# A change to a kernel

A Trainium2 kernel in raw Bass for eight cores. Each change is traced through the code before it is run; then its result is given, and at the end why.

## The inputs

From the reference program:

~~~python
kernel_name = 'mk_decoder_preln_d4_seqx_r8_9e159d'
~~~

The reference program's inputs, by name, type and shape, before any split over the cores:

~~~text
x: float32 [8, 256, 128]
ctx_1024: float32 [8, 64, 128]
mask_1xSxS2_if1: int32 [1, 256, 64]
L0_attn_Wq: float32 [128, 128]
L0_attn_Wk: float32 [128, 128]
L0_attn_Wv: float32 [128, 128]
L0_attn_Wo: float32 [128, 128]
L0_attn_norm_w: float32 [16]
L0_xattn_Wq: float32 [128, 128]
L0_xattn_bq: float32 [128]
L0_xattn_Wk: float32 [128, 128]
L0_xattn_bk: float32 [128]
L0_xattn_Wv: float32 [128, 128]
L0_xattn_bv: float32 [128]
L0_xattn_Wo: float32 [128, 128]
L0_xattn_bo: float32 [128]
L0_ffn_weight: float32 [128, 128]
L0_ffn_bias: float32 [128]
L1_attn_W_kv: float32 [128, 32]
L1_attn_g_kv: float32 [32]
L1_attn_W_kdec: float32 [32, 128]
L1_attn_W_vdec: float32 [32, 128]
L1_attn_W_q: float32 [128, 64]
L1_attn_W_qdec: float32 [64, 128]
L1_attn_W_krope: float32 [128, 512]
L1_attn_W_qrope: float32 [64, 512]
L1_attn_W_o: float32 [128, 128]
L1_ffn_centroids: float32 [16, 128]
L1_ffn_expert_biases: float32 [16]
L1_ffn_Wr: float32 [16, 128, 128]
L1_ffn_br: float32 [16, 128]
L1_ffn_Ws: float32 [2, 128, 128]
L1_ffn_bs: float32 [2, 128]
L2_attn_q_proj_weight: float32 [128, 128]
L2_attn_k_proj_weight: float32 [128, 128]
L2_attn_v_proj_weight: float32 [128, 128]
L2_attn_o_proj_weight: float32 [128, 128]
L2_xattn_Wq: float32 [128, 128]
L2_xattn_bq: float32 [128]
L2_xattn_Wk: float32 [128, 128]
L2_xattn_bk: float32 [128]
L2_xattn_Wv: float32 [128, 128]
L2_xattn_bv: float32 [128]
L2_xattn_Wo: float32 [128, 128]
L2_xattn_bo: float32 [128]
L2_ffn_router_w: float32 [64, 128]
L2_ffn_e_bias: float32 [64]
L2_ffn_gate_w: float32 [64, 128, 64]
L2_ffn_up_w: float32 [64, 128, 64]
L2_ffn_down_w: float32 [64, 64, 128]
L2_ffn_sh_gate_w: float32 [128, 256]
L2_ffn_sh_up_w: float32 [128, 256]
L2_ffn_sh_down_w: float32 [256, 128]
L3_attn_wq: float32 [128, 128]
L3_attn_wk: float32 [128, 128]
L3_attn_wv: float32 [128, 128]
L3_attn_wo: float32 [128, 128]
L3_attn_norm1_w: float32 [128]
L3_attn_norm2_w: float32 [128]
L3_attn_w1: float32 [512, 128]
L3_attn_w2: float32 [128, 512]
L3_attn_w3: float32 [512, 128]
L3_xattn_Wq: float32 [128, 128]
L3_xattn_bq: float32 [128]
L3_xattn_Aq: float32 [16, 128]
L3_xattn_Bq: float32 [128, 16]
L3_xattn_Wf: float32 [256, 128]
L3_xattn_bf: float32 [256]
L3_xattn_Af: float32 [16, 128]
L3_xattn_Bf: float32 [256, 16]
L3_xattn_Wp: float32 [128, 128]
L3_xattn_bp: float32 [128]
L3_xattn_Ap: float32 [16, 128]
L3_xattn_Bp: float32 [128, 16]
L3_ffn_Wr: float32 [8, 128]
L3_ffn_W1: float32 [8, 512, 128]
L3_ffn_b1: float32 [8, 512]
L3_ffn_W2: float32 [8, 128, 512]
L3_ffn_b2: float32 [8, 128]
~~~

## The kernel

This version passes the check below. Parts that the changes do not touch are left out, as marked.

~~~python
from contextlib import ExitStack, contextmanager
import numpy as np
import concourse.bass as bass
from concourse import mybir
F32 = mybir.dt.float32
F32R = mybir.dt.float32r
BF16 = mybir.dt.bfloat16
I32 = mybir.dt.int32
ALU = mybir.AluOpType
ACT = mybir.ActivationFunctionType
X = mybir.AxisListType.X
ds = bass.ds
P = 128
ALL = 8
B = 1
S = 256
T = S // P
ALL_TILES = ALL * T
C = 64
# ... lines 20 to 23 left out
        self.eng, self.sem, self.turn, self.per_turn, self.n = eng, sem, turn, per_turn, 0
# ... lines 25 to 32 left out
def layer(nc, net, name):
    with ExitStack() as own:
        sems = []
        kept = own.pop_all()
        def sem(what):
            sems.append(kept.enter_context(nc.semaphore(f"{name}_{what}")))
            return sems[-1]
        def sb(what, shape, dtype=F32):
            return own.enter_context(nc.sbuf_tensor(f"{name}_{what}", shape, dtype))
# ... lines 42 to 48 left out
        net.retired = (sems, kept)
# ... lines 50 to 67 left out
def norm_scales(dve, net, sem, some=slice(0, T), before=0):
# ... lines 69 to 75 left out
    own.settle()
    inverse_root(own, v, net.rstd[:, some], net.norm_b[:, some])
    assert own.n == norm_steps(tiles)
def normalise(dve, net, b, h, ready, tiles=T):
    for t in range(tiles):
        n = b * tiles + t
        dve.tensor_scalar(h[:, t, :].unsqueeze(1), net.x[:, ds(n, 1), :], net.mean[:, ds(n, 1)], net.rstd[:, ds(n, 1)],
                          ALU.subtract, ALU.mult).then_inc(ready, 1)
def residual(own, net, b, y, tiles=T):
    dve = own.eng
    rows = net.x[:, ds(b * tiles, tiles), :]
    own.done(dve.tensor_tensor(rows, rows, y, ALU.add))
    own.settle()
# ... lines 89 to 94 stand in the diff
    pool.tensor_copy(net.ident_bf, net.ident).then_inc(made, 1)
    for wide, field, times in ((net.late_keys, "late_keys", 4), (net.early_queries, "early_queries", 4),
                               (net.late_context, "late_context", 8), (net.early_rows, "early_rows", 2)):
        n = consts[field].shape[1]
        pool.tensor_copy(wide[:].rearrange("p (g s) -> p g s", s=n),
                         consts[field].unsqueeze(1).to_broadcast([P, times, n])).then_inc(made, 1)
    pool.memset(net.ones_bf[:], 1.0).then_inc(made, 1)
    pool.memset(net.mparts[:], 0.0).then_inc(made, 1)
    pool.memset(net.v1[:], 0.0).then_inc(made, 1)
    pool.wait_ge(made, 8)
    pool.memset(net.v1[:, :, :, D8:D8 + 1], 1.0).then_inc(made, 1)
    pool.tensor_copy(net.of_head[:], consts["of_head"].unsqueeze(2).to_broadcast([P, 16, P])).then_inc(made, 1)
    pool.tensor_copy(net.of_pair[:].rearrange("p g (j c) -> p (g j) c", j=2),
                     consts["of_head"].unsqueeze(2).to_broadcast([P, 16, C])).then_inc(made, 1)
def linear_attention(nc, net):
# ... lines 110 to 113 left out
    w = net.weights["L0_attn"]
    ident, tril_kq = net.ident, net.tril_kq
    ps = net.psum
    with layer(nc, net, "l0a") as (sem, sb):
        h, hT = sb("h", [P, 2, T, P]), sb("hT", [P, S])
        nmr = sb("nmr", [P, ALL_TILES])
        Wo = sb("Wo", [P, P])
        q, kz, k0 = sb("q", [P, 2, S]), sb("kz", [P, 2, 2, S]), sb("k0", [P, 2, P])
        v1 = sb("v1", [P, 2, T, H, 32])
        state = sb("state", [P, H, 32])
        sT = sb("sT", [P, T, H, P])
        oT = sb("oT", [P, G * S])
        ROWS = DUO * T * H
# ... lines 127 to 132 stand in the diff
        state_psum, state_ready, s_psum, s_ready = sem("state_psum"), sem("state_ready"), sem("s_psum"), sem("s_ready")
        o_psum, oT_ready, oTT_psum, raw_ready = sem("o_psum"), sem("oT_ready"), sem("oTT_psum"), sem("raw_ready")
        squared, on_ready, onT_psum, onT_ready, y_psum = sem("squared"), sem("on_ready"), sem("onT_psum"), sem("onT_ready"), sem("y_psum")
        rms_step, tail_step = sem("rms_step"), sem("tail_step")
        rms_steps, tail_steps = 3 + ROOT_STEPS, 1 + DUO * T
        V_READS, KQ_READS = 2, 3
        def scores(t):
            return ps[:, 0:4, t * 2 * P:(t + 1) * 2 * P].rearrange("p a (c s) -> p a c s", c=2)
        def lane(i):
            return slice(32 * i, 32 * i + 32)
        o_ps, oTT_ps, onT_ps, y_ps = ps[:, 4, :], ps[:, 5, :], ps[:, 5, :], ps[:, 5, :]
        kq_ps, state_ps = ps[:, 6, :], ps[:, 6, 0:H * E1]
        hT_ps, kv_ps = ps[:, 7, 0:S], ps[:, 7, 0:3 * P]
# ... lines 146 to 151 stand in the diff
                pool.memset(v1[:, :, :, :, D:E1], 1.0).then_inc(cleared, 1)
                make_constants(pool, net, made)
                for b in range(ALL):
                    duo = b // DUO
                    rows = slice(b % DUO * T * H, (b % DUO + 1) * T * H)
                    pool.wait_ge(raw_ready, b + 1)
                    if duo > 1:
                        pool.wait_ge(rms_step, rms_steps * (duo - 1))
                    pool.tensor_tensor(sq[:, duo % 2, rows], raw[:, duo % 2, rows], raw[:, duo % 2, rows], ALU.mult).then_inc(squared, 1)
                    if b % DUO == DUO - 1:
                        pool.wait_ge(rms_step, rms_steps * (duo + 1))
                        pool.wait_ge(onT_psum, duo)
# ... lines 164 to 169 stand in the diff
                    pe.wait_ge(kq_ready, KQ_READS * (b + 1))
                    pe.wait_ge(kv_ready, V_READS * (b + 1))
                    pe.matmul(state_ps.rearrange("p (h e) -> p h e", e=E1), k0[:, b % 2], v1[:, b % 2, 0, :, 0:E1],
                              start=True, stop=True).then_inc(state_psum, 1)
                def diagonal_turn(b):
                    pe.wait_ge(s_ready, T * b)
                    for t in range(T):
                        tokens = slice(t * P, (t + 1) * P)
                        for c in range(2):
                            for i in range(4):
                                last = pe.matmul(ps[:, i, (2 * t + c) * P:(2 * t + c + 1) * P], kz[lane(i), b % 2, c, tokens], q[lane(i), b % 2, tokens],
                                                 start=True, stop=True)
                    last.then_inc(s_psum, 1)
# ... lines 183 to 353 left out
def self_attention(nc, net, name, Projections, finish, finish_steps, before=None):
# ... lines 355 to 357 left out
    ps = net.psum
    with layer(nc, net, name) as (sem, sb):
# ... lines 360 to 411 left out
        with nc.Block(no_gpsimd_drain=True) as block:
            @block.gpsimd
            def _(pool):
                if prep.expands:
                    prep.pool_clear(pool)
                pool.memset(kT[:], 0.0).then_inc(cleared, 1)
                pool.memset(v1[:], 0.0).then_inc(cleared, 1)
                pool.memset(mparts[:], 0.0).then_inc(cleared, 1)
                pool.wait_ge(cleared, 3)
                pool.memset(v1[:, :, :, D8:D8 + 1], 1.0).then_inc(cleared, 1)
                for b in range(B):
                    if prep.expands:
                        prep.pool_add(pool, b)
                    pool.wait_ge(prep.v_taken, b + 1)
                    pool.wait_ge(o_psum, b)
                    pool.wait_ge(cleared, 4)
                    pool.tensor_tensor(v1[:, :, :, 0:D8], prep.v[:].rearrange("p (t h d) -> p t h d", t=T, h=H16),
# ... lines 429 to 434 stand in the diff
                        for part in prep.pe_expand:
                            part(pe, b)
                def operand_turn(b):
                    pe.wait_ge(prep.tok_ready, prep.TOK_PARTS * (b + 1))
                    for i in range(n_chunks):
                        n, g0, pairs = chunk(i)
                        out = slot(i).rearrange("p a c -> p (a c)").bitcast(dt)
                        if i >= SLOTS:
                            for half in operands:
                                pe.wait_ge(half, i - SLOTS + 1)
                        for g in range(pairs):
                            for t in range(T):
                                pair = prep.tok[:, n, t * H16 + 2 * (g0 + g):t * H16 + 2 * (g0 + g) + 2, :]
# ... lines 448 to 538 left out
                def columns_turn(b):
                    pe.wait_ge(on_ready, b + 1)
                    for t in range(T):
                        last = pe.transpose(onT_ps[:, t * P:(t + 1) * P],
                                            o[:, t * H16:(t + 1) * H16, :].rearrange("p h d -> p (h d)"), ident)
                    last.then_inc(onT_psum, 1)
                def final_turn(b):
                    pe.wait_ge(onT_ready, b + 1)
                    for t in range(T):
                        last = pe.matmul(y_ps[:, t * P:(t + 1) * P], onT[:, t * P:(t + 1) * P], w["Wo"], start=True, stop=True)
                    last.then_inc(y_psum, 1)
                prep.pe_input(pe, 0)
                prep.pe_project(pe, 0)
# ... lines 552 to 557 stand in the diff
                    act.wait_ge(mT_psum, b + 1)
                    act.copy(mT[:], mT_ps).then_inc(mT_ready, 1)
                    for i in range(6):
                        act.wait_ge(s2_psum, 6 * b + i + 1)
                        if i < 4:
                            out, shape = pT0[:, 4 * i:4 * i + 4, :], 2
                        else:
                            out, shape = pT1[:, 8 * (i - 4):8 * (i - 4) + 8, :], 4
                        act.activation(out, slot(i).rearrange("p a (h s) -> p (a h) s", h=shape), ACT.Exp,
                                       scale=prep.scale).then_inc(s2_read, 1)
                        if prep.expands and i == EXPAND_AT[0] and not (isinstance(b, int) and b == B - 1):
                            prep.act_expand(act, b + 1)
                def output_turn(b):
# ... lines 571 to 619 left out
def head_attention(nc, net, name, rows, pair_rope=False):
# ... lines 621 to 625 left out
    ps = net.psum
    A, Z = ps[:, 0:4, :], ps[:, 4:8, :]
    with layer(nc, net, name) as (sem, sb):
# ... lines 629 to 656 left out
        rows_ps = (ps[:, 3, :], ps[:, 2, :])
        cols_ps, y_ps = (ps[:, 5, 0:P], ps[:, 4, 0:P]), (ps[:, 7, 0:P], ps[:, 6, 0:P])
        def lane(i):
            return slice(32 * i, 32 * i + 32)
        with nc.Block(no_gpsimd_drain=True) as block:
            @block.gpsimd
            def _(pool):
                pool.wait_ge(q_ready, 1)
                pool.tensor_tensor(qz[:], qT[:].unsqueeze(1).to_broadcast([P, 4, S]), of_lane.unsqueeze(2).to_broadcast([P, 4, S]),
                                   ALU.mult).then_inc(qz_ready, 1)
                if pair_rope:
                    for t in range(T):
                        pool.tensor_scalar(net.y[:, t, :], net.x[:, t, :], net.mean[:, t:t + 1], net.rstd[:, t:t + 1],
# ... lines 670 to 675 stand in the diff
                            pe.matmul(ps[:, bank + i, :], ident_bf, net.late_keys[:], start=True, stop=False)
                    for i in range(4):
                        last = pe.matmul(ps[:, bank + i, :], qT[lane(i), queries], kz[lane(i), :, keys], start=not masked, stop=True)
                    last.then_inc(s1_psum, 1)
                def maxima(t):
                    for c in range(4):
                        last = pe.transpose(mT_ps[:, c * P:(c + 1) * P], mparts[:, t, c * P:(c + 1) * P], ident_bf)
                    last.then_inc(mT_psum, 1)
                def exponents(bank, t, keys, masked):
                    queries = slice(t * P, (t + 1) * P)
                    if masked:
                        for i in range(4):
                            pe.matmul(ps[:, bank + i, :], ident_bf, net.early_queries[:], start=True, stop=False)
                    for i in range(4):
                        pe.matmul(ps[:, bank + i, :], kT[lane(i), keys], qz[lane(i), :, queries], start=not masked, stop=False)
                    pe.wait_ge(mz_ready, 2 - t)
                    for i in range(4):
                        last = pe.matmul(ps[:, bank + i, :], ones_bf[lane(i), :], mz[lane(i), t, :], start=False, stop=True)
# ... lines 694 to 746 left out
                pe.wait_ge(m_step, 9)
                pe.wait_ge(s2_read, 2)
                maxima(0)
                pe.wait_ge(mz_ready, 2)
                exponents(4, 0, NARROW, True)
                pe.wait_ge(s2_read, 4)
                outputs(1, ((0, 0), (1, 1)))
                pe.wait_ge(s2_read, 6)
                outputs(0, ((2, 0),))
                rows_turn(1)
                rows_turn(0)
                columns_turn(1)
# ... lines 759 to 764 stand in the diff
                    act.wait_ge(net.loaded[name], 16)
                    act.activation(W[:].rearrange("p n d -> p (n d)"), w["projections"], ACT.Copy, scale=w["norm1_w"]).then_inc(scaled, 1)
                act.wait_ge(hT_psum, 1)
                act.copy(hT[:], hT_ps).then_inc(hT_ready, 1)
                if not pair_rope:
                    act.wait_ge(k_psum, 1)
                    act.copy(kT[:], k_ps[:, 0:S]).then_inc(k_ready, 1)
                act.wait_ge(k_ready, 1)
                for c in range(3 if pair_rope else 2):
                    act.activation(kz[:, c, :], kT[:], ACT.Copy, scale=of_lane[:, c:c + 1]).then_inc(kz_ready, 1)
                act.wait_ge(v_psum, 1)
                act.copy(v1[:, :, :, 0:D8], v_ps.rearrange("p (t h d) -> p t h d", t=T, h=H16)).then_inc(v_ready, 1)
                act.wait_ge(mT_psum, 1)
                act.copy(mz[:, 1, :], mT_ps).then_inc(mz_ready, 1)
                for i in range(6):
                    act.wait_ge(s2_psum, i + 1)
                    bank = (4, 0, 4)[i // 2] + 2 * (i % 2)
                    act.activation(p[:, i // 2, 8 * (i % 2):8 * (i % 2) + 8, :],
                                   ps[:, bank:bank + 2, :].rearrange("p a (h s) -> p (a h) s", s=P), ACT.Exp, scale=scale).then_inc(s2_read, 1)
# ... lines 784 to 791 left out
            def _(dve):
# ... lines 793 to 818 left out
                def maxima(n, bank):
                    dve.wait_ge(s1_psum, n + 1)
                    dve.tensor_reduce(nmax[:, n, :], ps[:, bank:bank + 4, :].rearrange("p a (h s) -> p (a h) s", s=P), X, ALU.max,
# ... lines 822 to 877 left out
def residual_biased(own, net, b, y, bias, tiles=T):
# ... lines 879 to 886 left out
def cross_attention(nc, net, name):
# ... lines 888 to 892 left out
    ps = net.psum
    with layer(nc, net, name) as (sem, sb):
# ... lines 895 to 927 left out
        with nc.Block(no_gpsimd_drain=True) as block:
            @block.gpsimd
            def _(pool):
# ... lines 931 to 945 left out
                    for j in range(2):
                        pool.wait_ge(vb_ready, 2 * b + j)
                        pool.wait_ge(kb_ready, b + 1)
                        rows = slice(C * j, C * j + C)
                        pool.tensor_copy(vb[rows, :, D8 * j:D8 * j + D8],
                                         v[rows, ds(b, 1), :].rearrange("p a (g j d) -> p (a g) j d", j=2, d=D8)[:, :, j, :]).then_inc(vb_ready, 1)
                def second_keys_turn(b):
                    pool.wait_ge(s2_psum, 2 * b)
                    pool.wait_ge(vb_ready, 2 * b)
                    spread_keys(b, kb2, kb2_ready, 1)
                pool.wait_ge(cleared, 4)
                pool.wait_ge(k_ready, 1)
                pool.wait_ge(v_ready, B)
# ... lines 959 to 964 stand in the diff
                        pe.matmul(ps[:, 0, n * P:(n + 1) * P], w[left], w[right], start=True, stop=True).then_inc(low_psum, 1)
                    pe.wait_ge(low_ready, 4)
                pe.matmul(ps[:, 1, 0:B * C], W["Wk"], net.ctxT[:, 0:B * C], start=True, stop=True).then_inc(k_psum, 1)
                for b in range(B):
                    if b >= 2:
                        pe.wait_ge(v_ready, b - 1)
                    pe.matmul(ps[:, 3 + b % 2, 0:P], net.ctxT2[:, b, :], W["Wv"], start=True, stop=True).then_inc(v_psum, 1)
                def input_turn(b):
                    pe.wait_ge(h_ready, T * (b + 1))
                    for t in range(T):
                        last = pe.transpose(hT_ps[:, t * P:(t + 1) * P], h[:, t, :], ident)
                    last.then_inc(hT_psum, 1)
# ... lines 977 to 1023 left out
                            last = pe.transpose(oTT_ps[:, (2 * t + a) * P:(2 * t + a + 1) * P], oT[:, a, t * P:(t + 1) * P], ident)
                    last.then_inc(oTT_psum, 1)
                def columns_turn(b):
                    pe.wait_ge(on_ready, b + 1)
                    pe.wait_ge(tail_step, final_steps * b)
                    for t in range(T):
                        last = pe.transpose(onT_ps[:, t * P:(t + 1) * P],
                                            o[:, t * PAIRS:(t + 1) * PAIRS, :, :].rearrange("p g j d -> p (g j d)"), ident)
                    last.then_inc(onT_psum, 1)
                def final_turn(b):
                    pe.wait_ge(onT_ready, b + 1)
                    for t in range(T):
                        last = pe.matmul(y_ps[:, t * P:(t + 1) * P], onT[:, t * P:(t + 1) * P], W["Wo"], start=True, stop=True)
# ... lines 1037 to 1042 stand in the diff
                act.wait_ge(k_psum, 1)
                act.activation(kT[:], ps[:, 1, 0:B * C], ACT.Identity, bias=w["bk"]).then_inc(k_ready, 1)
                def input_turn(b):
                    act.wait_ge(hT_psum, b + 1)
                    act.copy(hT[:], hT_ps).then_inc(hT_ready, 1)
                def query_turn(b):
                    act.wait_ge(q_psum, b + 1)
                    act.wait_ge(s2_psum, 2 * b)
                    act.activation(qT[:], q_ps, ACT.Identity, bias=w["bq"]).then_inc(q_ready, 1)
                def maxima_turn(b):
                    act.wait_ge(mT_psum, b + 1)
                    act.copy(mT[:], mT_ps).then_inc(mT_ready, 1)
                def exponents(b, i):
# ... lines 1056 to 1207 left out
def mixture(nc, net, name, E=0, take=0, groups=0, normed=None, kind="gated", shared=0, rows=None):
    PAIR, RING, WEIGHTS_AT, DOWN_FROM, LAG = 2, 8, 1, 6, 2
    w = net.weights[name]
    ps, ident = net.psum, net.ident
# ... lines 1212 to 1218 left out
    with layer(nc, net, name) as (sem, sb):
# ... lines 1220 to 1242 left out
        with nc.Block(no_gpsimd_drain=True) as block:
# ... lines 1244 to 1260 left out
            if E:
                @block.sync
                def _(sp):
                    sp.wait_ge(wT_ready, 1)
                    sp.dma_start(net.scratch[0:E, :], wT[:]).then_inc(w_stored, 16)
                    sp.wait_ge(w_stored, 16)
                    if gated:
                        by_half = net.scratch[0:E, :].rearrange("(u j) s -> j u s", j=2)
                        for q in range(4):
                            part = slice(q * units // 4, (q + 1) * units // 4)
                            for j in range(2):
                                sp.dma_start(spread[j * P // 2:(j + 1) * P // 2, part, :],
                                             by_half[j:j + 1, part, :].rearrange("j u s -> (j u) s").partition_broadcast(P // 2)).then_inc(spread_loaded[q], 16)
                    else:
# ... lines 1275 to 1280 stand in the diff
                    last = pe.transpose(hT_ps[:, t * P:(t + 1) * P], h[:, t, :], ident)
                last.then_inc(hT_psum, 1)
                pe.wait_ge(hT_ready, 1)
                if E:
                    for t in range(T):
                        last = pe.matmul(logits_ps[:, t * E:(t + 1) * E], hT[:, t * P:(t + 1) * P], w["router"], start=True, stop=True)
                    last.then_inc(router.logits_psum, 1)
                started = []
                def down(n):
                    pe.wait_ge(hidden_ready, n + 1)
                    for j in range(PAIR):
                        last = pe.matmul(y_ps, piece(n, j, parts - 1), hidden[:, n % RING, j, :], start=not started,
# ... lines 1293 to 1310 left out
                            last = pe.matmul(wT_ps[:, t * P:(t + 1) * P], router.weights[:, t, :], ident, start=True, stop=True)
                        last.then_inc(wT_psum, 1)
                        if "ybias" in w:
                            pe.wait_ge(wT_ready, 1)
                            pe.matmul(y_ps, w["ybias"], wT[:], start=not started, stop=False)
                            started.append(1)
                    if (late < own_first and n >= LAG) or (E and n >= own_first + DOWN_FROM):
                        down(late)
                        late += 1
                while late < steps:
                    down(late)
                    late += 1
                pe.wait_ge(yT_ready, 1)
# ... lines 1324 to 1329 stand in the diff
                act.copy(hT[:], hT_ps).then_inc(hT_ready, 1)
                def step(n):
                    act.wait_ge(up_psum, n + 1)
                    if gated:
                        if n >= 2:
                            act.wait_ge(act_ready, n - 1)
                        act.activation(gate[:, n % 2].rearrange("p j s -> p (j s)"), up_ps(n, 0), ACT.Silu).then_inc(gate_ready, 1)
                    else:
                        if n >= RING:
                            act.wait_ge(down_done, n - RING + 1)
                        for j in range(PAIR):
                            last = act.activation(hidden[:, n % RING, j, :], up_ps(n, 0)[:, j * S:(j + 1) * S], ACT.Gelu,
                                                  bias=w["b1"][:, PAIR * n + j:PAIR * n + j + 1])
# ... lines 1343 to 1390 left out
def l1_mixture(nc, net):
# ... lines 1392 to 1394 left out
    ps, ident = net.psum, net.ident
    QUADS = E // WIDE
    HELD = 3
    with layer(nc, net, name) as (sem, sb):
        router = Router(name, w, E, 2, 0, None, sem, sb)
        h, hT = sb("h", [P, T, P]), sb("hT", [P, S])
        wT = sb("wT", [E, S])
        acc = sb("acc", [P, T, P])
        bias = sb("bias", [P, P])
        norm_step, h_ready, hT_psum, hT_ready = sem("norm_step"), sem("h_ready"), sem("hT_psum"), sem("hT_ready")
        quad_psum, shared_psum, wT_psum, wT_ready, bias_psum = sem("quad_psum"), sem("shared_psum"), sem("wT_psum"), sem("wT_ready"), sem("bias_psum")
        acc_step, tail_step = sem("acc_step"), sem("tail_step")
        hT_ps, logits_ps, wT_ps = ps[:, 7, 0:S], ps[:, 7, S:S + T * E], ps[0:E, 7, 0:S]
        shared_ps, bias_ps = ps[:, 6, 0:S], ps[:, 6, S:2 * S]
        def quad_ps(q, t):
            return ps[:, (2 * q + t) % (2 * HELD), :]
        with nc.Block(no_gpsimd_drain=True) as block:
            @block.gpsimd
            def _(pool):
# ... lines 1414 to 1419 stand in the diff
                    last = pe.transpose(hT_ps[:, t * P:(t + 1) * P], h[:, t, :], ident)
                last.then_inc(hT_psum, 1)
                pe.wait_ge(hT_ready, 1)
                for t in range(T):
                    last = pe.matmul(logits_ps[:, t * E:(t + 1) * E], hT[:, t * P:(t + 1) * P], w["router"], start=True, stop=True)
                last.then_inc(router.logits_psum, 1)
                def quad(q):
                    pe.wait_ge(net.loaded[f"L1_ffn_experts{q}"], 16)
                    for t in range(T):
                        rhs = experts[:, WIDE * q:WIDE * (q + 1), :].rearrange("p e o -> p (e o)")
                        pe.matmul(quad_ps(q, t), hT[:, t * P:(t + 1) * P], rhs, start=True, stop=True).then_inc(quad_psum, 1)
                for t in range(T):
                    for n in range(N_SHARED):
                        last = pe.matmul(shared_ps[:, t * P:(t + 1) * P], hT[:, t * P:(t + 1) * P], w["shared"][:, n * P:(n + 1) * P],
                                         start=(n == 0), stop=(n == N_SHARED - 1))
                last.then_inc(shared_psum, 1)
                for q in range(HELD):
                    quad(q)
                pe.wait_ge(router.routed, 1)
                for t in range(T):
                    last = pe.matmul(wT_ps[:, t * P:(t + 1) * P], router.weights[:, t, :], ident, start=True, stop=True)
                last.then_inc(wT_psum, 1)
                pe.wait_ge(wT_ready, 1)
                for t in range(T):
                    last = pe.matmul(bias_ps[:, t * P:(t + 1) * P], wT[:, t * P:(t + 1) * P], w["ybias"], start=True, stop=True)
# ... lines 1445 to 1450 stand in the diff
                act.copy(hT[:], hT_ps).then_inc(hT_ready, 1)
                act.wait_ge(router.raw_ready, 1)
                act.wait_ge(router.shifted, 1)
                act.activation(router.scores[:], router.raw[:], ACT.Exp).then_inc(router.scored, 1)
                act.wait_ge(wT_psum, 1)
                act.copy(wT[:], wT_ps).then_inc(wT_ready, 1)
            @block.vector
            def _(dve):
                dve.wait_ge(net.loaded[name], 16)
                norm_scales(dve, net, norm_step)
                dve.wait_ge(norm_step, NORM_STEPS)
                dve.wait_ge(router.set_up, 2)
                normalise(dve, net, 0, h, h_ready)
# ... lines 1464 to 1503 left out
def whole_cross(nc, net, name, batches, per):
# ... lines 1505 to 1509 left out
    ps = net.psum
    with layer(nc, net, name) as (sem, sb):
# ... lines 1512 to 1518 left out
        keep, penalty = sb("keep", [P, T, C]), sb("penalty", [P, T, C])
# ... lines 1520 to 1529 left out
        tail_steps = 1 + TT + (1 if projected else 0)
        hT_ps, q_ps, s_ps = ps[:, 0, 0:SS], ps[:, 1, 0:SS], ps[:, 2, 0:TT * C]
        pT_ps, o_ps, y_ps = ps[0:C, 3, 0:SS], ps[:, 4, 0:SS], ps[:, 5, 0:SS]
        last_use = o_psum if projected else y_psum
        with nc.Block(no_gpsimd_drain=True) as block:
            @block.gpsimd
            def _(pool):
                if projected:
                    pool.wait_ge(v_ready, batches)
                for b in range(TURNS):
                    pool.wait_ge(last_use, b)
                    if not projected:
                        pool.wait_ge(net.loaded["ctx_rows"], 16)
# ... lines 1543 to 1548 stand in the diff
                    for b in range(batches):
                        if b >= 2:
                            pe.wait_ge(v_ready, b - 1)
                        pe.matmul(ps[0:C, 3 + b % 2, 0:P], net.ctxT[:, b * C:(b + 1) * C], w["Wv"], start=True, stop=True).then_inc(v_psum, 1)
                    pe.wait_ge(v_ready, batches)
                    pe.wait_ge(k_ready, 1)
                def input_turn(b):
                    pe.wait_ge(h_ready, TT * (b + 1))
                    for t in range(TT):
                        last = pe.transpose(hT_ps[:, t * P:(t + 1) * P], h[:, t, :], ident)
                    last.then_inc(hT_psum, 1)
                def query_turn(b):
                    if projected:
# ... lines 1562 to 1577 left out
                    pe.wait_ge(tail_step, tail_steps * b)
                    if projected:
                        for j in range(per):
                            last = pe.matmul(o_ps[:, j * S:(j + 1) * S], vb[:, j, :], pT[:, j * S:(j + 1) * S], start=True, stop=True)
                        last.then_inc(o_psum, 1)
                    else:
                        for t in range(TT):
                            last = pe.matmul(y_ps[:, t * P:(t + 1) * P], pT[:, t * P:(t + 1) * P], vb[:, t // T, :], start=True, stop=True)
                        last.then_inc(y_psum, 1)
                def final_turn(b):
                    if projected:
                        pe.wait_ge(oT_ready, b + 1)
                        for t in range(TT):
# ... lines 1591 to 1596 stand in the diff
                    act.wait_ge(net.loaded[name], 16)
                    act.wait_ge(k_psum, 1)
                    act.activation(kT[:], ps[:, 6, :], ACT.Identity, bias=w["bk"]).then_inc(k_ready, 1)
                def input_turn(b):
                    act.wait_ge(hT_psum, b + 1)
                    act.wait_ge(s_psum, b)
                    act.copy(hT[:], hT_ps).then_inc(hT_ready, 1)
                def query_turn(b):
                    if projected:
                        act.wait_ge(q_psum, b + 1)
                        act.activation(qT[:], q_ps, ACT.Identity, bias=w["bq"]).then_inc(q_ready, 1)
                def score_turn(b):
                    act.wait_ge(max_ready, b + 1)
# ... lines 1610 to 1620 left out
            def _(dve):
                norm_scales(dve, net, norm_step, slice(0, batches * T))
                if projected:
                    dve.wait_ge(net.loaded[name], 16)
                    dve.wait_ge(net.loaded["mask"], 16)
                    dve.tensor_scalar(keep[:], net.mask[:], 0, None, ALU.not_equal).then_inc(mask_ready, 1)
                    dve.wait_ge(mask_ready, 1)
                    dve.tensor_scalar(penalty[:], keep[:], -1.0, 1.0e9, ALU.add, ALU.mult).then_inc(mask_ready, 1)
# ... lines 1629 to 1635 left out
                def score_turn(b):
# ... lines 1637 to 1639 left out
                    if projected:
                        for j in range(per):
                            own.done(dve.scalar_tensor_tensor(s[:, j * T:(j + 1) * T, :], scores[:, j * T:(j + 1) * T, :], scale, keep[:], ALU.mult, ALU.mult))
# ... lines 1643 to 1665 left out
def l0_cross(nc, net):
# ... lines 1667 to 1670 left out
    ps, ident = net.psum, net.ident
    with layer(nc, net, name) as (sem, sb):
# ... lines 1673 to 1677 left out
        keep, penalty = sb("keep", [P, T, C]), sb("penalty", [P, T, C])
# ... lines 1679 to 1691 left out
        amax_ps = ps[:, 3, 0:P]
        k_ps, v_ps, map_ps, bias_ps, values_ps = ps[:, 4, :], ps[:, 5, :], ps[:, 6, :], ps[0:1, 7, :], ps[0:C, 4:6, :]
        with nc.Block(no_gpsimd_drain=True) as block:
            @block.gpsimd
            def _(pool):
                pool.memset(ones[:], 1.0).then_inc(ones_ready, 1)
                pool.wait_ge(ctx_ready, 1)
                for j in range(2):
                    pool.tensor_copy(net.ctxT2[:, :, j * C:(j + 1) * C], net.ctxT[:, 0:B * C].rearrange("p (b c) -> p b c", c=C)).then_inc(ctx_ready, 1)
                pool.wait_ge(net.loaded[name], 16)
                for b in range(TURNS):
                    pool.wait_ge(h_ready, TT * (b + 1))
                    rows = net.x[:, b * TT:(b + 1) * TT, :]
# ... lines 1705 to 1710 stand in the diff
                    pe.wait_ge(hT_ready, b)
                    for t in range(TT):
                        last = pe.transpose(hT_ps[:, t * P:(t + 1) * P], h[:, t, :], ident)
                    last.then_inc(hT_psum, 1)
                def score_turn(b):
                    pe.wait_ge(hT_ready, b + 1)
                    pe.wait_ge(s_step, 2 * b)
                    for t in range(TT):
                        own = slice((DUO * b + t // T) * C, (DUO * b + t // T + 1) * C)
                        pe.matmul(s_ps[:, t * C:(t + 1) * C], hT[:, t * P:(t + 1) * P], key_map[:, own], start=True, stop=False)
                        last = pe.matmul(s_ps[:, t * C:(t + 1) * C], ones[:], key_bias[:, own], start=False, stop=True)
                    last.then_inc(s_psum, 1)
                def probs_turn(b):
# ... lines 1724 to 1744 left out
                input_turn(0)
                pe.wait_ge(k_ready, 1)
                pe.matmul(map_ps, w["WqT"], kT[:], start=True, stop=True).then_inc(map_psum, 1)
                pe.matmul(bias_ps, w["bq"], kT[:], start=True, stop=True).then_inc(map_psum, 1)
                pe.wait_ge(v_ready, 1)
                for b in range(ALL):
                    last = pe.matmul(values_ps[:, b // 4, (b % 4) * P:(b % 4 + 1) * P], vT[:, b * C:(b + 1) * C], w["Wo"], start=True, stop=True)
                last.then_inc(values_psum, 1)
                pe.wait_ge(amax_ready, 1)
                pe.transpose(amax_ps, amax[:].to_broadcast([P, P]), ident).then_inc(amax_psum, 1)
                pe.wait_ge(quant_step, 1)
                pe.wait_ge(map_ready, 2)
# ... lines 1757 to 1762 stand in the diff
                act.wait_ge(ctx_psum, 1)
                act.copy(net.ctxT[:], k_ps).then_inc(ctx_ready, 1)
                act.wait_ge(kv_psum, 1)
                act.activation(kT[:], k_ps, ACT.Identity, bias=w["bk"]).then_inc(k_ready, 1)
                act.wait_ge(kv_psum, 2)
                act.activation(vT[:], v_ps, ACT.Identity, bias=w["bv"]).then_inc(v_ready, 1)
                def input_turn(b):
                    act.wait_ge(hT_psum, b + 1)
                    act.wait_ge(s_psum, b)
                    act.copy(hT[:], hT_ps).then_inc(hT_ready, 1)
                def next_input_turn(b):
                    if b > 0:
# ... lines 1775 to 1792 left out
            def _(dve):
# ... lines 1794 to 1797 left out
                def score_turn(b):
                    own = Steps(dve, s_step, b, 2)
                    by_batch = [v.rearrange("p (j c) -> p j c", j=DUO) for v in (s_ps, s[:].rearrange("p t c -> p (t c)"))]
                    both = [m[:].rearrange("p t c -> p (t c)").unsqueeze(1).to_broadcast([P, DUO, T * C]) for m in (keep, penalty)]
# ... lines 1802 to 1835 left out
                dve.tensor_scalar(keep[:], net.mask[:], 0, None, ALU.not_equal).then_inc(mask_ready, 1)
                dve.wait_ge(mask_ready, 1)
                dve.tensor_scalar(penalty[:], keep[:], -1.0, 1.0e9, ALU.add, ALU.mult).then_inc(mask_ready, 1)
# ... lines 1839 to 1874 left out
def quantised_linear(nc, net):
    TURNS, TT, SS = B, T, S
    w = net.weights["L0_ffn"]
    ps = net.psum
    with layer(nc, net, "L0_ffn") as (sem, sb):
        h = sb("h", [P, T, P])
        ends = sb("ends", [P, 2, ALL_TILES])
        amax, amax_all = sb("amax", [P, 1]), sb("amax_all", [P, 1])
        scale, inverse = sb("scale", [P, 1]), sb("inverse", [P, 1])
        both = sb("both", [P, 1])
        v, power, hq = sb("v", [P, SS]), sb("power", [P, SS]), sb("hq", [P, SS], BF16)
        hqT = sb("hqT", [P, SS], BF16)
        y = sb("y", [P, TT, P])
        norm_step, h_ready, max_step, scale_step, amax_ready, amax_psum = (
            sem("norm_step"), sem("h_ready"), sem("max_step"), sem("scale_step"), sem("amax_ready"), sem("amax_psum"))
        quant_step, hq_ready, hqT_psum, hqT_ready, y_psum = sem("quant_step"), sem("hq_ready"), sem("hqT_psum"), sem("hqT_ready"), sem("y_psum")
        y_read, tail_step = sem("y_read"), sem("tail_step")
        hqT_ps = ps[:, 0, :].bitcast(BF16)[:, 0:SS]
        y_ps = ps[:, 1, 0:SS]
        amax_ps = ps[:, 2, 0:P]
# ... lines 1895 to 1900 stand in the diff
                    for t in range(TT):
                        last = pe.transpose(hqT_ps[:, t * P:(t + 1) * P], hq[:, t * P:(t + 1) * P], net.ident_bf)
                    last.then_inc(hqT_psum, 1)
                def product_turn(b):
                    pe.wait_ge(hqT_ready, b + 1)
                    pe.wait_ge(y_read, b)
                    for t in range(TT):
                        last = pe.matmul(y_ps[:, t * P:(t + 1) * P], hqT[:, t * P:(t + 1) * P], net.w_quantised[:], start=True, stop=True)
                    last.then_inc(y_psum, 1)
# ... lines 1910 to 1915 stand in the diff
                    act.wait_ge(hqT_psum, b + 1)
                    act.wait_ge(y_psum, b)
                    act.copy(hqT[:], hqT_ps).then_inc(hqT_ready, 1)
            @block.vector
            def _(dve):
                norm_scales(dve, net, norm_step, slice(0, ALL_TILES))
                dve.wait_ge(norm_step, norm_steps(ALL_TILES))
                own = Steps(dve, max_step, 0, 4)
                for n in range(2):
                    own.done(dve.tensor_tensor(ends[:, n, :], net.ends[:, n, :], net.mean, ALU.subtract))
                own.settle()
                for n in range(2):
                    own.done(dve.tensor_tensor(ends[:, n, :], ends[:, n, :], net.rstd[:], ALU.mult))
# ... lines 1929 to 1965 left out
        self.net, self.w, self.ps = net, net.weights[name], ps
# ... lines 1967 to 2082 left out
        self.net, self.w = net, net.weights["L3_attn_ffn"]
    STEPS = T + 3 + ROOT_STEPS
    def scales(self, dve, sem):
        net = self.net
# ... lines 2087 to 2109 left out
    "L1_attn": l1_attention, "L1_xattn": l1_cross, "L1_ffn": l1_mixture,
    "L2_attn": l2_attention, "L2_xattn": l2_cross, "L2_ffn": l2_mixture,
    "L3_attn": l3_attention, "L3_xattn": l3_cross, "L3_ffn": l3_mixture,
}
def prologue(nc, net, held):
    def keep(name, shape, dtype):
        return held.enter_context(nc.sbuf_tensor(name, shape, dtype))
    net.ident_bf = keep("ident_bf", [P, P], BF16)[:]
    net.late_keys, net.early_queries = keep("late_keys", [P, 4 * P], BF16), keep("early_queries", [P, 4 * P], BF16)
    net.late_context, net.early_rows = keep("late_context", [P, 8 * C], BF16), keep("early_rows", [P, 2 * C], BF16)
    net.of_head, net.of_pair = keep("of_head", [P, 16, P], BF16), keep("of_pair", [P, 8, P], BF16)
    net.w_quantised, net.w_inverse = keep("w_quantised", [P, P], BF16), keep("w_inverse", [P, 1], F32)
    net.ctxT = keep("ctxT", [P, ALL * C], F32)
# ... lines 2123 to 2128 stand in the diff
def program(nc, inputs, fields, out, names=tuple(LAYERS)):
    with ExitStack() as held:
        class net:
            pass
        net.psum = held.enter_context(nc.psum_tensor("psum", [P, 8, 512], F32))
        net.x = held.enter_context(nc.sbuf_tensor("x", [P, ALL_TILES, P], F32))
        net.loaded = {}
        net.stats = held.enter_context(nc.sbuf_tensor("stats", [P, ALL_TILES, 6], F32))
        net.moments = held.enter_context(nc.sbuf_tensor("moments", [P, ALL_TILES, 2], F32))
        net.mean, net.var = net.moments[:, :, 0], net.moments[:, :, 1]
        net.rstd, net.norm_a, net.norm_b, net.root2 = (
            held.enter_context(nc.sbuf_tensor(name, [P, ALL_TILES], F32)) for name in ("rstd", "norm_a", "norm_b", "root2"))
        net.ends = held.enter_context(nc.sbuf_tensor("ends", [P, 2, ALL_TILES], F32))
        net.y = held.enter_context(nc.sbuf_tensor("y", [P, T, P], F32))
        net.mask = held.enter_context(nc.sbuf_tensor("mask", [P, T, C], I32))
        net.weights, net.experts, net.retired = {}, {}, ([], None)
        net.ctx = held.enter_context(nc.sbuf_tensor("ctx", [P, ALL * C // P, P], F32))
        net.ctx_rows = held.enter_context(nc.sbuf_tensor("ctx_rows", [C, B, P], F32))
# ... lines 2147 to 2155 left out
        net.ident = net.weights["ident"]["ident"]
        net.tril_kq = net.weights["consts"]["tril_kq"]
        net.ctx_dram = inputs["ctx"]
        net.scratch = nc.dram_tensor("scratch", (64, S), F32, kind="Internal").ap()
# ... lines 2160 to 2334 left out
~~~

## The check

Each version is built for the chip and then run in the instruction-level simulator with its race detector on. The run must end, and the outputs must be finite and agree with the reference within bounds. A version can fail by a data race, a semaphore race, a deadlock, NaN or inf, wrong values, a read of memory that it has not written, or a refusal by the build. The simulator fills memory that was never written with NaN and refuses most reads of bytes that still belong to an earlier tile. The race detector takes semaphore waits and drains, with what follows from them, as order. Queue order serves between TensorE's matmuls and transposes, except in the row-tile case below; on another engine it does not order a compute instruction's write after an earlier compute instruction's read, whatever the distance. It also counts as data races, when nothing orders them, two engines on one PSUM bank and 32-partition quadrant, reads included; two matmuls from different row tiles of one tiling mode into one bank and quadrant; and two Pool instructions in which different Q7 cores both read or both write the same 16 partitions, the cores being counted from each operand's start partition. A wait on an engine's compute instruction covers its earlier compute instructions. Most reads of SBUF or PSUM bytes last written under another tensor's name are refused, padding included.

## Change 1, to the kernel above

~~~diff
--- before.py
+++ after.py
@@ -89,6 +89,9 @@
     for t in range(tiles):
         own.done(dve.bn_stats(net.stats[:, ds(b * tiles + t, 1), :], net.x[:, ds(b * tiles + t, 1), :]))
 RESIDUAL_STEPS = 1 + T
+def keep_warm(pe, net, times, bank=7):
+    for _ in range(times):
+        pe.matmul(net.psum[:, bank, :], net.zeros_bf[:, 0:P], net.zeros_bf[:], start=True, stop=True)
 def make_constants(pool, net, made):
     consts = net.weights["consts"]
     pool.wait_ge(net.loaded["consts"], 16)
@@ -127,6 +130,7 @@
         raw, sq = sb("raw", [P, 2, ROWS, E1]), sb("sq", [P, 2, ROWS, E1])
         var, den, rms, tmp = (sb(n, [P, ROWS]) for n in ("var", "den", "rms", "tmp"))
         on, onT = sb("on", [P, ROWS, D]), sb("onT", [P, DUO * S])
+        zeroed = sem("zeroed")
         moments, cleared, made, norm_step, centred = sem("moments"), sem("cleared"), sem("made"), sem("norm_step"), sem("centred")
         h_ready, hT_psum, hT_ready, wo_ready = sem("h_ready"), sem("hT_psum"), sem("hT_ready"), sem("wo_ready")
         kv_psum, kq_psum, kv_ready, kq_ready = sem("kv_psum"), sem("kq_psum"), sem("kv_ready"), sem("kq_ready")
@@ -146,6 +150,7 @@
         with nc.Block(no_gpsimd_drain=True) as block:
             @block.gpsimd
             def _(pool):
+                pool.memset(net.zeros_bf[:], 0.0).then_inc(zeroed, 1)
                 pool.memset(v1[:], 0.0).then_inc(cleared, 1)
                 pool.memset(state[:], 0.0).then_inc(cleared, 1)
                 pool.wait_ge(cleared, 2)
@@ -164,6 +169,8 @@
                         pool.tensor_tensor(on[:], raw[:, duo % 2, :, 0:D], rms[:].unsqueeze(2).to_broadcast([P, ROWS, D]), ALU.mult).then_inc(on_ready, 1)
             @block.tensor
             def _(pe):
+                pe.wait_ge(zeroed, 1)
+                keep_warm(pe, net, 20)
                 pe.wait_ge(net.loaded["L0_attn"], 16)
                 pe.wait_ge(net.loaded["ident"], 16)
                 def state_turn(b):
@@ -429,6 +436,7 @@
                                        v1[:, :, :, D8:D8 + 1].to_broadcast([P, T, H16, D8]), ALU.mult).then_inc(prep.v_ready, 1)
             @block.tensor
             def _(pe):
+                keep_warm(pe, net, 9)
                 pe.wait_ge(net.loaded[name], 16)
                 def first_expand(b):
                     if is_first(b):
@@ -552,6 +560,7 @@
                 in_turn(pe, [(0, score_turn), (-1, last_output_turn), (0, exponent_turn),
                              (-1, rows_turn)] + [(1, first_expand)] * prep.expands
                              + [(-1, columns_turn), (1, operand_turn), (-1, final_turn)])
+                keep_warm(pe, net, 3, 0)
             @block.scalar
             def _(act):
                 def exponent_turn(b):
@@ -670,6 +679,7 @@
                                            ALU.subtract, ALU.mult).then_inc(kept, 1)
             @block.tensor
             def _(pe):
+                keep_warm(pe, net, 9)
                 def scores(bank, queries, keys, masked):
                     if masked:
                         for i in range(4):
@@ -759,6 +769,7 @@
                 columns_turn(0)
                 final_turn(1)
                 final_turn(0)
+                keep_warm(pe, net, 3, 3)
             @block.scalar
             def _(act):
                 if pair_rope:
@@ -959,6 +970,7 @@
                 in_turn(pool, [(1, keys_turn), (0, values_turn), (1, second_keys_turn)])
             @block.tensor
             def _(pe):
+                keep_warm(pe, net, 9)
                 pe.wait_ge(net.loaded[name], 16)
                 if lora:
                     for n, (_, left, right) in enumerate(low_parts):
@@ -1037,6 +1049,7 @@
                     last.then_inc(y_psum, 1)
                 in_turn(pe, [(0, score_turn), (-1, output_turn), (1, input_turn), (-1, rows_turn), (0, maxima_turn), (1, query_turn),
                              (0, lambda b: exponents(b, 0)), (-1, columns_turn), (0, lambda b: exponents(b, 1)), (-1, final_turn)])
+                keep_warm(pe, net, 3, 2)
             @block.scalar
             def _(act):
                 act.wait_ge(net.loaded[name], 16)
@@ -1275,6 +1288,7 @@
                         sp.dma_start(spread[:], net.scratch[0:E, :].partition_broadcast(P)).then_inc(spread_loaded[0], 16)
             @block.tensor
             def _(pe):
+                keep_warm(pe, net, 9)
                 pe.wait_ge(net.loaded[name], 16)
                 pe.wait_ge(h_ready, T)
                 for t in range(T):
@@ -1324,6 +1338,7 @@
                 for t in range(T):
                     last = pe.transpose(rows_ps[:, t * P:(t + 1) * P], yT[:, t * P:(t + 1) * P], ident)
                 last.then_inc(y_psum, 1)
+                keep_warm(pe, net, 3, 2)
             @block.scalar
             def _(act):
                 act.wait_ge(hT_psum, 1)
@@ -1414,6 +1429,7 @@
                 router.constants(pool)
             @block.tensor
             def _(pe):
+                keep_warm(pe, net, 9)
                 pe.wait_ge(net.loaded[name], 16)
                 pe.wait_ge(h_ready, T)
                 for t in range(T):
@@ -1445,6 +1461,7 @@
                 last.then_inc(bias_psum, 1)
                 pe.wait_ge(acc_step, T * (1 + WIDE))
                 quad(HELD)
+                keep_warm(pe, net, 3, 2)
             @block.scalar
             def _(act):
                 act.wait_ge(hT_psum, 1)
@@ -1543,6 +1560,7 @@
                     pool.tensor_copy(vb[:], v[:, per * b:per * b + per, :]).then_inc(vb_ready, 1)
             @block.tensor
             def _(pe):
+                keep_warm(pe, net, 9)
                 if projected:
                     pe.wait_ge(net.loaded[name], 16)
                     pe.matmul(ps[:, 6, :], w["Wk"], net.ctxT[:], start=True, stop=True).then_inc(k_psum, 1)
@@ -1591,6 +1609,7 @@
                             last = pe.matmul(y_ps[:, t * P:(t + 1) * P], oT[:, t * P:(t + 1) * P], w["Wo"], start=True, stop=True)
                         last.then_inc(y_psum, 1)
                 in_turn(pe, [(0, score_turn), (-1, probs_turn), (1, input_turn), (-1, output_turn), (1, query_turn), (-1, final_turn)], TURNS)
+                keep_warm(pe, net, 3, 7)
             @block.scalar
             def _(act):
                 if projected:
@@ -1705,6 +1724,7 @@
                     pool.tensor_tensor(rows, rows, w["bo"].unsqueeze(1).to_broadcast([P, TT, P]), ALU.add).then_inc(biased, 1)
             @block.tensor
             def _(pe):
+                keep_warm(pe, net, 9)
                 pe.wait_ge(net.loaded[name], 16)
                 def input_turn(b):
                     pe.wait_ge(h_ready, TT * (b + 1))
@@ -1757,6 +1777,7 @@
                 pe.wait_ge(ones_ready, 1)
                 pe.wait_ge(values_ready, 1)
                 in_turn(pe, [(0, score_turn), (-1, probs_turn), (1, next_input_turn), (-1, output_turn)], TURNS)
+                keep_warm(pe, net, 3, 7)
             @block.scalar
             def _(act):
                 act.wait_ge(net.loaded[name], 16)
@@ -1895,6 +1916,7 @@
         with nc.Block(no_gpsimd_drain=True) as block:
             @block.tensor
             def _(pe):
+                keep_warm(pe, net, 9)
                 def columns_turn(b):
                     pe.wait_ge(hq_ready, b + 1)
                     pe.wait_ge(hqT_ready, b)
@@ -1910,6 +1932,7 @@
                 pe.wait_ge(amax_ready, 1)
                 pe.transpose(amax_ps, amax[:].to_broadcast([P, P]), net.ident).then_inc(amax_psum, 1)
                 in_turn(pe, [(0, product_turn), (1, columns_turn)], TURNS)
+                keep_warm(pe, net, 3, 7)
             @block.scalar
             def _(act):
                 for b in range(TURNS):
@@ -2123,6 +2146,7 @@
     net.ctxT2 = keep("ctxT2", [P, B, 2 * C], F32)
     net.head_rows, net.of_lane = net.weights["consts"]["head_rows"], net.weights["consts"]["of_lane"]
     net.ones_bf = keep("ones_bf", [P, P], BF16)
+    net.zeros_bf = keep("zeros_bf", [P, 4 * P], BF16)
     net.v1 = keep("v1", [P, T, H16, 32], F32)
     net.mparts = keep("mparts", [P, T, 4 * (P + 1)], BF16)
 X_LOADS = 4
~~~

### Trace

1. Hunks in order.
 - New helper `keep_warm`: `times` matmuls, stationary `net.zeros_bf[:, 0:P]`, moving `net.zeros_bf[:]` (512 columns), output one whole bank, all 128 partitions, `start=True, stop=True`, no increment. Default bank 7.
 - `linear_attention`: new semaphore `zeroed`; a Pool memset of `net.zeros_bf`; TensorE waits `zeroed >= 1`, then 20 matmuls into bank 7.
 - `self_attention`: 9 into bank 7 at the start, 3 into bank 0 at the end.
 - `head_attention`: 9 into bank 7, 3 into bank 3.
 - `cross_attention`: 9 into bank 7, 3 into bank 2.
 - `mixture`: 9 into bank 7, 3 into bank 2.
 - `l1_mixture`: 9 into bank 7, 3 into bank 2 after `quad(HELD)`.
 - `whole_cross`, `l0_cross`, `quantised_linear`: 9 into bank 7, 3 into bank 7.
 - `prologue`: `net.zeros_bf`, [128, 512] BF16, 1024 bytes per partition.

2. Operand legality. Stationary is [128, 128] bf16 and moving is [128, 512] bf16, both in SBUF from partition 0. The output is 512 fp32, exactly 2048 bytes, which is one bank. The Trainium skill's PSUM page limits a matmul output to one bank, and this one fills it. Legal.

3. Who writes `zeros_bf` before the first read? `pool.memset(net.zeros_bf[:], 0.0).then_inc(zeroed, 1)` covers all 512 columns; `pe.wait_ge(zeroed, 1)` stands in front of the 20 matmuls. One increment, one wait at 1. `zeroed` is never met by another increment. Later layers read the same held tensor, never rewritten in the printed lines, and their TensorE queue has already passed that wait. Closed. The growth is 1 KiB, and the SBUF total cannot be formed because the allocations are partly left out.

4. Bank 7 at the start of `linear_attention`. `hT_ps, kv_ps = ps[:, 7, 0:S], ps[:, 7, 0:3 * P]` are written later by the same TensorE queue, with `start=True` on fresh groups as far as printed. TensorE matmuls complete in program order, so the zeros land before the real data. Readers wait on semaphores attached to those later matmuls. The block boundary code is left out, so whether a late reader of earlier code overlaps is not decided here.

5. End of `self_attention`, bank 0. Do exponent reads of bank 0 remain? The exponent turn reads `slot(i)`, and the last product turns on TensorE need those exponents. `final_turn` waits `onT_ready`, which lies after them. Where `onT_ps` and `y_ps` live is left out. No printed line contradicts bank 0 being free.

6. End of `head_attention`, bank 3. `rows_ps = (ps[:, 3, :], ps[:, 2, :])`. Rows 0 are transposed into bank 3 and consumed before `columns_turn(0)` can have its input, and `final_turn(0)` follows. `cols_ps` and `y_ps` are in banks 5, 4, 7, 6. Bank 3 has no pending reader by the printed names, so the late outputs still being read are elsewhere.

7. `cross_attention` and `mixture`, bank 2. The bank assignments of `y_ps`, `up_ps` and `rows_ps` are left out in both. Nothing is decided.

8. `l1_mixture`, bank 2. The line is `return ps[:, (2 * q + t) % (2 * HELD), :]` with `HELD = 3`, T = 2.
 - quad 0: t=0 bank 0, t=1 bank 1.
 - quad 1: t=0 bank 2, t=1 bank 3.
 - quad 2: banks 4 and 5.
 - quad 3: 6 % 6 = 0 and 7 % 6 = 1.
 TensorE issues quads 0, 1, 2, then the weights transpose and the bias product into `bias_ps` (bank 6). Then `pe.wait_ge(acc_step, T * (1 + WIDE))`, `quad(HELD)`, and `keep_warm(pe, net, 3, 2)`.
 Question: has quad 1's bank 2 been read by then?

9. Counting `acc_step`. `rhs` has WIDE experts side by side over one bank, so 512 / 128 makes WIDE 4, and the wait is for 2 * 5 = 10. The natural reading is T steps that start `acc`, plus WIDE steps per t for one quad: 2 + 8 = 10. That is exactly what frees banks 0 and 1 for quad 3. Quad 1's steps would be 11 to 18, quad 2's 19 to 26. The accumulation lines on VectorE are left out, but the wait would be short if it had to cover more than one quad, and quad 3 needs only banks 0 and 1. Ten steps cannot hold two quads' 16 expert products at one per step.

10. After the wait, what holds the zero matmuls back? `quad(3)` waits only for `L1_ffn_experts3`, a load. `keep_warm` has no wait. So at `acc_step` = 10 TensorE may run quad 3 and then three matmuls with `start=True` into the whole of bank 2, while VectorE is at steps 11 onward, reading quad 1, t=0, from bank 2. No semaphore from VectorE beyond 10 is waited on by TensorE before that write. The skill's PSUM page states that a TensorE write and a VectorE read on one bank and quadrant at once raise a collision, and the check counts an unordered pair as a race. Besides that, the zeros replace quad 1's products for t=0 when they land first, so values may change too.

11. `l0_cross` end, bank 7: `bias_ps` is read before `key_bias` is used, and TensorE waits `map_ready >= 2` ahead of the turns; closed. `whole_cross` uses banks 0 to 6 and `quantised_linear` banks 0 to 2 by the printed names, so bank 7 has no reader there.

12. Weighing. The `l1_mixture` tail write into bank 2 lacks an order against VectorE's reads of quad 1, on every schedule as far as the race detector's ordering goes; wrong values would be a consequence. The memset of zeros is guarded and operands are legal. The forecast is a data race on PSUM bank 2, the remaining uncertainty being the left-out accumulation lines.

Verdict before the run: it fails with a data race (chance of passing: 7 in 100).

### Result

The version failed with a data race.

~~~text
PsumBankConflict: PSUM bank conflict (core 0): PE WRITE(psum) and the earlier DVE READ(psum) both use PSUM bank 2, partitions 0-31, and nothing orders them: the earlier instruction is DVE instruction #419 and engine PE is only synchronized with DVE instructions through #412.
Prior Instruction I-2482 : DVE TensorScalarPtr wait:S[L1_ffn_acc_step]>=15 out=[dt.float32@L1_ffn_acc_set:[[256, 128], [1, 128]]] in=[dt.float32@psum_set+1408:[[4096, 128], [1, 128]], dt.float32@L1_ffn_scores_set+7:[[32, 128], [1, 1]], dt.float32@L1_ffn_acc_set:[[256, 128], [1, 128]]] op0=AluOpType.mult reverse0=False op1=AluOpType.add reverse1=False apply_transpose=False is_tensor_scalar_addr=False is_scalar_tensor_tensor=True is_tensor_tensor_scan=False negate_second_output=False  update:S[L1_ffn_acc_step]++1 layer=L1_ffn
Current Instruction I-2378 :  PE Matmult out=[dt.float32@psum_set+1024:[[4096, 128], [1, 512]]] in=[dt.bfloat16@zeros_bf_set:[[512, 128], [1, 512]], dt.bfloat16@zeros_bf_set:[[512, 128], [1, 128]]] start_tensor_calc=True stop_tensor_calc=True tile_size=(128, 128) tile_position=(0, 0)  layer=L1_ffn
~~~

## Trying a fix

Step 10 found this fault. The message's read at `psum_set+1408` is column 384 of bank 2: quad 1, t=0, its fourth expert. TensorE is covered through DVE #412, which fits acc_step 10; the read is #419. Bank 7's printed consumers precede `wT_ready` or `router.routed`, already awaited.

~~~diff
--- before.py
+++ after.py
@@ -1462,5 +1462,5 @@
                 pe.wait_ge(acc_step, T * (1 + WIDE))
                 quad(HELD)
-                keep_warm(pe, net, 3, 2)
+                keep_warm(pe, net, 3, 7)
             @block.scalar
             def _(act):
~~~

The three matmuls now write bank 7, whose `hT_ps`, `logits_ps` and `wT_ps` are likely all read before `hT_ready`, `router.routed` and `wT_ready`, each awaited by TensorE earlier. No count or space changes. The risk is a fault hidden by the first: the tails of `mixture`, `cross_attention` and `self_attention` use banks 2, 2 and 0, whose readers are partly left out, and some of those layers run later. A pass is more likely than not. Chance of passing: 83 in 100.

The patched version passed the check.

The run confirms that the race is gone with the three matmuls in bank 7; it was not run on a chip. The patch cures the fault: the tail no longer writes a bank with unread products, and it adds no wait. All three matmuls stay, so nothing of the change is given up. That the reads of `logits_ps` end before `router.routed` rests on left-out lines. The tails in `mixture`, `cross_attention` and `self_attention` passed only together with the rest.

## Why change 1 failed

The deciding rule comes from the check: two engines on one PSUM bank and quadrant must be ordered, reads included. Before the change, the TensorE writes after the wait for `acc_step` were those of `quad(HELD)`, in banks 0 and 1, which the awaited count frees; bank 2 was not written again in this layer by the printed lines.

A chip would be harmed if the two overlap: the skill's PSUM page reports a collision error and wrong reads, and zeros landing first would also wipe unread products.

The trace in hindsight. The forecast was right, by the right cause. Steps 8 to 10 decided it. The message supports step 9's count, which rested on left-out accumulation lines: #412 fits `acc_step` 10, so #419 fits step 17, inside the trace's 11 to 18 for quad 1. Steps 4 to 7 rested partly or wholly on left-out lines; step 6's claim that late outputs are elsewhere stands on the printed banks of `cols_ps` and `y_ps`, while the last reads of bank 3 itself are left out. The patched version keeps those other calls, so the check accepts them.

To carry over. When a matmul with no wait of its own is added after a partial wait on a reader's step counter, map its bank to the ring slot it belongs to and count whether the awaited value covers every read of that slot, not just the slots the next real product reuses.
